# A change to a kernel

A Trainium2 kernel in raw Bass. Each change is traced through the code before it is run; then its result is given, and at the end why.

## The inputs

From the reference program:

~~~python
kernel_name = 'mk_sandwich_d1_jaxref_r8_1efdc5'
~~~

The reference program's inputs, by name, type and shape:

~~~text
L0_attn_in_sequence_bwc: float32 [2, 2048, 128]
L0_attn_projection_1nck: float32 [1, 16, 128, 8]
L0_attn_halves: float32 [16, 28]
L0_attn_diagonals_nk: float32 [16, 8]
L0_attn_mixer_w: float32 [128, 128]
L0_attn_mixer_b: float32 [128]
L0_ffn_gate_w: float32 [8, 128]
L0_ffn_beta: float32 [8]
L0_ffn_gate_proj_w: float32 [8, 128, 256]
L0_ffn_up_proj_w: float32 [8, 128, 256]
L0_ffn_down_proj_w: float32 [8, 256, 128]
L0_ffn_shared_gate_w: float32 [1, 128, 256]
L0_ffn_shared_up_w: float32 [1, 128, 256]
L0_ffn_shared_down_w: float32 [1, 256, 128]
~~~

## The kernel

This version passes the check below. Parts that the changes do not touch are left out, as marked.

~~~python
from contextlib import ExitStack
import concourse.bass as bass
from concourse import mybir
F32 = mybir.dt.float32
F32R = mybir.dt.float32r
BF16 = mybir.dt.bfloat16
I32 = mybir.dt.int32
U32 = mybir.dt.uint32
ALU = mybir.AluOpType
ACT = mybir.ActivationFunctionType
AX = mybir.AxisListType
P = 128
G = 4
EPS = 1e-5
TOPK = 2
def build_sandwich(nc, x, proj, halves, diag, mixer_w, mixer_b, gate_w, beta,
                   wg, wu, wd, sg, su, sd, out):
    B, W, C = x.shape
    H, K = diag.shape
    E, _, M = wg.shape
    MC = M // P
    TPB = W // P
    QS = TPB // G
    STEPS = B * QS
    TILES = B * TPB
    T = B * W
    assert C == P and H * K == P and B == 2 and TOPK * M == 4 * P and STEPS == E
    REGION = T + P
    XN, W0, W1, DEST, ID, PS = 0, P, P + 1, P + 2, P + 3, P + 4
    SENT_ROW = P + 4
    ROW = 2 * P + 4
    ALL_ROWS = E * REGION
    UNROLL = 12
    FIRST = (T + (E - 1) * (P - 1)) // P
    SECOND = FIRST
    SLOTS = FIRST + SECOND
    EARLY = 5
    LATE = FIRST - UNROLL
    assert (EARLY * G * P - E * (P - 1)) // P >= UNROLL
    NOWHERE = ALL_ROWS + P
    SENT = 16 * G
    RING = 24
    GROUPS = -(-SLOTS // UNROLL)
    x_v = x.rearrange("b (p j) c -> p b j c", p=P)
    out_v = out.rearrange("b (p j) c -> p b j c", p=P)
    with ExitStack() as ctx:
        def sb(name, shape, dt=F32):
            return ctx.enter_context(nc.sbuf_tensor(name, shape, dt))
        def sem(name):
            return ctx.enter_context(nc.semaphore(name))
        low_d = nc.dram_tensor("lower_rows", [ALL_ROWS + P, SENT_ROW], F32).ap()
        high_d = nc.dram_tensor("higher_rows", [ALL_ROWS + P, ROW], F32).ap()
        res_d = nc.dram_tensor("token_results", [T, C], F32).ap()
        res_v = res_d.rearrange("(p t) c -> p t c", p=P)
        X = sb("X", [P, B, TPB, C])
        xnT = sb("xnT", [P, B, TPB * P])
        x1 = sb("x1", [P, B, TPB, C])
        DIRECT = STEPS - 2
        yshT = sb("yshT", [P, DIRECT, G * P])
        h_last = sb("h_last", [P, STEPS - DIRECT, MC, G * P])
        gu_f = sb("gu_f", [P, E + 1, 2 * M])
        down = sb("down", [P, E + 1, MC, C])
        down_nmean = sb("down_nmean", [P, E + 1, MC])
        warm = sb("warm", [P, G * P], BF16)
        ident = sb("ident", [P, P])
# ... lines 66 to 73 left out
        bias_hi = sb("bias_hi", [2, C], F32R)
        bias_2 = sb("bias_2", [2, C], F32R)
        iota_r = sb("iota_r", [1, SECOND])
        upto = sb("upto", [1, E, E])
        regbase = sb("regbase", [P, TOPK * E])
        mhalf = sb("mhalf", [P, 2, G])
        table_in = sb("table_in", [P, G])
        empty_row = sb("empty_row", [P, ROW])
        eps_col = sb("eps_col", [P, 1])
        root = [sb(f"root{u}", [P, G]) for u in range(2)]
        guess = [sb(f"guess{u}", [P, G]) for u in range(2)]
        guess2 = [sb(f"guess2_{u}", [P, G]) for u in range(2)]
        Wc = sb("Wc", [P, H, K])
        WT = sb("WT", [P, P])
        mix = sb("mix", [P, C])
        mixT = sb("mixT", [P, C])
        mixb = sb("mixb", [P, 1])
        ucomp = sb("ucomp", [P, K])
        dcomp = sb("dcomp", [P, 1])
        ubig = sb("ubig", [P, P])
        udiag = sb("udiag", [P, P])
        iddiag = sb("iddiag", [P, P])
        metric = sb("metric", [P, P])
        LT = sb("LT", [P, P])
# ... lines 98 to 111 left out
        sumsq = [sb(f"sumsq{u}", [P, G]) for u in range(2)]
        vpe = [sb(f"vpe_{u}", [P, 2, G]) for u in range(2)]
        rstd = [sb(f"rstd_{u}", [P, 2, G]) for u in range(2)]
# ... lines 115 to 122 left out
        hT = [[X[:, i // QS, i % QS * G:(i % QS + 1) * G, :].rearrange("p i c -> p (i c)"),
               xnT[:, i // QS, i % QS * G * P:(i % QS + 1) * G * P]] for i in range(DIRECT)]
# ... lines 125 to 162 left out
        COPIES = 6
        AHEAD = 4
        BEHIND = 3
# ... lines 166 to 171 left out
        junk = [work[:, 1 + u].rearrange("p v (i c) -> p (v i) c", c=C) for u in range(2)]
        first_y = X
        bank = [ctx.enter_context(nc.psum_tensor(f"bank{i}", [P, 512], F32)) for i in range(8)]
# ... lines 175 to 182 left out
        ubigT_ps = bank[0][:, 0:P]
        warm_ps = bank[2]
        attn_ps = [bank[i % 2] for i in range(STEPS)]
        xT_ps = ysh_ps = bank[2]
        lg_ps = bank[3][:, 0:G * E].rearrange("p (i e) -> p i e", i=G)
        pre_ps = bank[3][:, 128:128 + (G + 1) * TOPK * E].rearrange("p (i e) -> p i e", i=G + 1)
        gate_ps = [bank[4], bank[6]]
        up_ps = [bank[5], bank[7]]
        slot_ps = [bank[n] for n in (1, 3, 4, 5, 6, 7, 0, 2)]
        z_ps = bank + bank[0:1]
        x_in = [sem(f"x_in{n}") for n in range(STEPS)]
        attn_w_in = sem("attn_w_in")
        metric_in = sem("metric_in")
        router_w_in = sem("router_w_in")
        shared_in = sem("shared_in")
        gu_in = sem("gu_in")
        down_in = sem("down_in")
        zeroed = sem("zeroed")
        pool_chain = sem("pool_chain")
# ... lines 202 to 268 left out
        slot_hid = sem("slot_hid")
        y_mm = sem("y_mm")
        first_done = sem("first_done")
        first_landed = sem("first_landed")
        sum2_done = sem("sum2_done")
        store_out = [sem(f"store_out{v}") for v in range(RING)]
        y_in = [sem(f"y_in{n}") for n in range(STEPS)]
        units = [(n, 0, G) for n in range(STEPS - 1)] + [(STEPS - 1, 0, G // 2), (STEPS - 1, G // 2, G // 2)]
        UNITS = len(units)
        ROOT = 5
        root_done = sem("root_done")
        newton_c = sem("newton_c")
        z_mm = sem("z_mm")
        sumsq4_done = sem("sumsq4_done")
        ln4_c = sem("ln4_c")
        sum_done = sem("sum_done")
        out_sent = sem("out_sent")
        block = ctx.enter_context(nc.Block())
        def after(eng, s, value):
            if not isinstance(value, int) or value > 0:
                eng.wait_ge(s, value)
        def ring(r):
            return r % RING
        def uses(v):
            return len(range(v, SLOTS, RING))
        def group(j):
            return slice(j * UNROLL, min((j + 1) * UNROLL, SLOTS))
        def length(j):
            return min(UNROLL, SLOTS - j * UNROLL)
        def wait_tables(eng, j):
            if j == 0:
                eng.wait_ge(early_tables, 1)
            else:
                eng.wait_ge(expert_table, 1)
            if (j + 1) * UNROLL > FIRST:
                eng.wait_ge(second_tables, 1)
        def tiles(t, s):
            return t[:, s // QS, s % QS * G:(s % QS + 1) * G]
        def tile(t, s, i):
            return t[:, s // QS, s % QS * G + i, :]
        def bc(ap, axis, shape):
            return ap.unsqueeze(axis).to_broadcast(shape)
        @block.sync
        def _(sp):
            for s in range(QS):
                sp.dma_start(tiles(X, s), tiles(x_v, s)).then_inc(x_in[s], 16)
            sp.dma_start(Wc[:], proj[0].rearrange("n c k -> c n k")).then_inc(attn_w_in, 16)
            sp.dma_start(mix[:], mixer_w).then_inc(attn_w_in, 16)
            sp.dma_start(mixb[:], mixer_b.rearrange("(c a) -> c a", a=1), allow_slow_non_contiguous=True).then_inc(attn_w_in, 16)
            for s in range(QS, STEPS):
                sp.dma_start(tiles(X, s), tiles(x_v, s)).then_inc(x_in[s], 16)
            sp.dma_start(gw[:], gate_w).then_inc(router_w_in, 16)
            sp.dma_start(beta_bc[:], bc(beta, 0, [P, E])).then_inc(router_w_in, 16)
            sp.dma_start(gu_f[:, E, 0:M], sg[0]).then_inc(shared_in, 16)
            sp.dma_start(gu_f[:, E, M:2 * M], su[0]).then_inc(shared_in, 16)
            sp.dma_start(down[:, E, :, :], sd[0].rearrange("(a p) h -> p a h", p=P)).then_inc(shared_in, 16)
            sp.dma_start(gu_f[:, 0:E, 0:M], wg.rearrange("e h m -> h e m")).then_inc(gu_in, 16)
            sp.dma_start(gu_f[:, 0:E, M:2 * M], wu.rearrange("e h m -> h e m")).then_inc(gu_in, 16)
            for e in range(E):
                sp.dma_start(down[:, e, :, :], wd[e].rearrange("(a p) h -> p a h", p=P)).then_inc(down_in, 16)
            sp.wait_ge(route_consts, 1)
            sp.dma_start(low_d[ALL_ROWS:ALL_ROWS + P, :], empty_row[:, 0:SENT_ROW]).then_inc(empty_out, 16)
            sp.dma_start(high_d[ALL_ROWS:ALL_ROWS + P, :], empty_row[:]).then_inc(empty_out, 16)
            first_row = [sp.alloc_register(f"first_row{v}") for v in range(UNROLL)]
            def load(r):
                after(sp, store_out[ring(r)], r // RING * 16)
                row = sp.snap(first_row[r % UNROLL], min_val=0, max_val=ALL_ROWS)
                if r < FIRST:
                    sp.dma_start(rowt[ring(r)][:, 0:SENT_ROW], low_d[bass.ds(row, P), :]).then_inc(row_in[ring(r)], 16)
                else:
                    sp.dma_start(rowt[ring(r)][:, :], high_d[bass.ds(row, P), :]).then_inc(row_in[ring(r)], 16)
            sp.wait_ge(early_tables, 1)
            sp.wait_ge(rows_out[0], SENT * EARLY)
# ... lines 342 to 360 left out
                    sp.wait_ge(high_pads, 16 * (E - 1))
                if r >= FIRST:
                    b = r - FIRST
                    sp.wait_ge(first_landed, sp.value_load(need_i[0:1, b:b + 1], min_val=UNROLL, max_val=FIRST))
                load(r)
                if RING <= r < RING + E - 1:
                    e = E + 1 + r - RING
                    row = sp.snap(pad_at[e], min_val=0, max_val=ALL_ROWS)
                    sp.dma_start(high_d[bass.ds(row, P), :], empty_row[:]).then_inc(high_pads, 16)
            for v in range(RING):
                sp.wait_ge(store_out[v], 16 * uses(v))
            for s in range(STEPS):
                sp.dma_start(tiles(first_y, s)[:, 0:G // 2], res_v[:, s * G:s * G + G // 2, :]).then_inc(y_in[s], 16)
            for n, (s, at, count) in enumerate(units):
                sp.wait_ge(sum_done, n + 1)
                sp.dma_start(tiles(out_v, s)[:, at:at + count], tiles(first_y, s)[:, at:at + count]).then_inc(out_sent, 16)
            sp.wait_ge(out_sent, 16 * UNITS)
        @block.gpsimd
        def _(gp):
            done = [0]
            def link(ins):
                done[0] += 1
                ins.then_inc(pool_chain, 1)
                gp.wait_ge(pool_chain, done[0])
            nc.gpsimd.memset(mhalf[:], -0.5)
            nc.gpsimd.memset(ucomp[:], 0.0).then_inc(zeroed, 1)
# ... lines 387 to 390 left out
            nc.gpsimd.tensor_scalar(lower[:], ident[0:2, 0:1], 1.0, None, ALU.subtract)
            nc.gpsimd.tensor_scalar(centre[:], ident[:], 1.0 / P, None, ALU.subtract).then_inc(consts, 1)
            link(nc.gpsimd.memset(headmask[:], 1.0))
            link(nc.gpsimd.affine_select(out=headmask[:], in_=headmask[:], compare_op=ALU.is_ge, fill=0.0,
# ... lines 395 to 413 left out
            def ln1(s):
                gp.wait_ge(mv1_done, s + 1)
                nc.gpsimd.tensor_scalar(nmean1[:, s, :], mv1[:, s, :, 0], -1.0, None, ALU.mult)
                gp.wait_ge(vpe1_done, s + 1)
                link(nc.gpsimd.tensor_tensor(rstd1[:, s, :], vpe1[:, s, :], mhalf[:, 0, :], ALU.pow))
                nc.gpsimd.tensor_tensor(shift1[:, s, :], nmean1[:, s, :], rstd1[:, s, :],
                                        ALU.mult).then_inc(ln1_done, 1)
            for s in range(QS):
                ln1(s)
            gp.wait_ge(metric_in, 16 * K)
            nc.gpsimd.tensor_tensor(ubig[:].rearrange("p (h k) -> p h k", h=H),
                                    bc(ucomp[:], 1, [P, H, K]), headmask[:], ALU.mult).then_inc(metric_ready, 1)
            link(nc.gpsimd.tensor_scalar(iddiag[:], ident[:], dcomp[:], None, ALU.mult))
            gp.wait_ge(metric_ready, 1)
            nc.gpsimd.tensor_tensor(udiag[:], ubig[:], iddiag[:], ALU.add).then_inc(metric_ready, 1)
            ln1(QS)
# ... lines 430 to 440 left out
            def powers(i, lo=0, hi=2):
                u = i % 2
                if lo == 0:
                    gp.wait_ge(vpe3_done, i + 1)
                    after(gp, xt_done, (i - 1) * G)
                if hi == 2:
                    gp.wait_ge(vpe2_done, i + 2)
                    after(gp, x1_done, i * G)
                ins = nc.gpsimd.tensor_tensor(rstd[u][:, lo:hi, :], vpe[u][:, lo:hi, :], mhalf[:, lo:hi, :], ALU.pow)
# ... lines 450 to 453 left out
            def scatter(i):
                gp.wait_ge(src_done, i + 1)
                for n in range(G):
                    nc.gpsimd.indirect_dma_start(
                        low_d, bass.IndirectOffsetOnAxis(ap=slot[i][:, n:n + 1], axis=0),
                        src[i][:, n, :], None).then_inc(rows_out[i >= EARLY], 16)
            powers(-1, lo=1)
            ln1(QS + 2)
# ... lines 462 to 468 left out
            def landed(r):
                gp.wait_ge(store_out[ring(r)], 16 * (r // RING + 1))
                gp.sem_inc(first_landed, 1)
            for r in range(FIRST):
                gp.wait_ge(first_done, r + 1)
                nc.gpsimd.indirect_dma_start(
                    high_d, bass.IndirectOffsetOnAxis(ap=rowt[ring(r)][:, DEST:DEST + 1].bitcast(U32), axis=0),
                    rowt[ring(r)][:, :], None, bounds_check=ALL_ROWS - 1, oob_is_err=False
                ).then_inc(store_out[ring(r)], 16)
                if r >= 3:
                    landed(r - 3)
            for r in range(FIRST - 3, FIRST):
                landed(r)
            for r in range(FIRST, SLOTS):
                gp.wait_ge(sum2_done, r - FIRST + 1)
                nc.gpsimd.indirect_dma_start(
                    res_d, bass.IndirectOffsetOnAxis(ap=rowt[ring(r)][:, ID:ID + 1].bitcast(U32), axis=0),
                    rowt[ring(r)][:, PS:PS + P], None, bounds_check=T - 1, oob_is_err=False
                ).then_inc(store_out[ring(r)], 16)
            for n, (s, at, count) in enumerate(units[:ROOT]):
                u = n % 2
                after(gp, sum_done, n - 1)
                gp.wait_ge(sumsq4_done, n + 1)
                nc.gpsimd.tensor_scalar(vpe[u][:, 1, 0:count], sumsq[u][:, 0:count], 1.0 / P, EPS, ALU.mult,
                                        ALU.add).then_inc(ln4_c, 1)
                gp.wait_ge(ln4_c, 2 * n + 1)
                nc.gpsimd.tensor_tensor(rstd[u][:, 1, 0:count], vpe[u][:, 1, 0:count], mhalf[:, 0, 0:count],
                                        ALU.pow).then_inc(ln4_c, 1)
        @block.scalar
        def _(act):
            act.wait_ge(zeroed, 1)
            nc.scalar.activation(table_in[:], mhalf[:, 0, :], ACT.Silu)
            act.dma_start(dcomp[:], diag.rearrange("h (k a) -> (h k) a", a=1),
                          allow_slow_non_contiguous=True).then_inc(metric_in, 16)
            off = 0
            for k in range(K - 1):
                act.dma_start(ucomp[k:P:K, k + 1:K], halves[:, off:off + K - 1 - k],
                              allow_slow_non_contiguous=True).then_inc(metric_in, 16)
                off += K - 1 - k
            def normalise(s, first, last):
                if first == 0:
                    act.wait_ge(ln1_done, s + 1)
                    after(act, gram_tr, s - 3)
                for i in range(first, last):
                    nc.scalar.activation(xn[s % 4][:, i, :], tile(X, s, i), ACT.Identity, bias=shift1[:, s, i:i + 1],
                                         scale=rstd1[:, s, i:i + 1]).then_inc(xn_done, 1)
            def weight_copy(n, dst, of):
                act.wait_ge(prep_mm, n)
                nc.scalar.activation(dst[:], of, ACT.Copy).then_inc(prep_sb, 1)
            def gram_copy(b):
                act.wait_ge(gram_done, b + 1)
                nc.scalar.activation(S_sb[b][:], S_ps[b], ACT.Copy).then_inc(chain_sb[b], 1)
            def chain_copy(b, n, dst):
                act.wait_ge(chain_mm[b], n)
                nc.scalar.activation(dst[b][:], chain_ps[b], ACT.Copy).then_inc(chain_sb[b], 1)
            def LT_copy():
                act.wait_ge(LT_mm, 1)
                nc.scalar.activation(LT[:], LT_ps, ACT.Copy).then_inc(LT_sb, 1)
            def squares(i):
                act.wait_ge(attn_mm, i + 1)
                after(act, vpe2_done, i - 1)
                for n in range(G):
                    last = nc.scalar.activation(junk[i % 2][:, n, :], attn_ps[i][:, n * P:(n + 1) * P], ACT.Square,
                                                accum_out=sumsq[i % 2][:, n:n + 1])
                last.then_inc(sumsq_done, 1)
            def xT_copy(i):
                act.wait_ge(xT_tr, i + 1)
                after(act, gu_mm, (i - 1) * MC)
                nc.scalar.activation(xT[i % 2][:], xT_ps[:, :], ACT.Copy).then_inc(xT_sb, 1)
            def tanh(i):
                act.wait_ge(lgb_done, i + 1)
                after(act, prob_c, (i - 1) * 2)
                nc.scalar.activation(th[i % 2][:], lg_ps, ACT.Tanh, scale=0.5).then_inc(th_done, 1)
            def silu(i, a):
                act.wait_ge(gu_mm, i * MC + a + 1)
                after(act, hid_done, (i - 1) * MC + a + 1)
                nc.scalar.activation(silT[a][:], gate_ps[a][:, :], ACT.Silu).then_inc(silu_done, 1)
            def ysh_copy(i):
                act.wait_ge(ysh_mm, i + 1)
                nc.scalar.activation(yshT[:, i, :], ysh_ps[:, :], ACT.Copy).then_inc(ysh_done, 1)
            def centre_down(e, n):
                for a in range(MC):
                    last = nc.scalar.activation(down_junk[:, a, :], down[:, e, a, :], ACT.Copy, scale=-1.0 / C,
                                                accum_out=down_nmean[:, e, a:a + 1])
                last.then_inc(down_c, 1)
                act.wait_ge(down_c, 2 * n + 1)
                for a in range(MC):
                    last = nc.scalar.activation(down[:, e, a, :], down[:, e, a, :], ACT.Identity,
                                                bias=down_nmean[:, e, a:a + 1])
                last.then_inc(down_c, 1)
            def row_copy(r):
                act.wait_ge(rowT_tr, r + 1)
                after(act, slot_mm, r - 5)
                nc.scalar.activation(xTr[r % 6][:], slot_ps[r % 8][:, 0:P], ACT.Copy).then_inc(xTr_done, 1)
            gate_of = [act.alloc_register(f"gate_of{v}") for v in range(UNROLL)]
            def gate_experts(j):
                wait_tables(act, j)
                act.reg_load(gate_of[0:length(j)], exp_i[0:1, group(j)])
            def weight_copy_of(r):
                at = 0
                e = act.snap(gate_of[r % UNROLL], min_val=0, max_val=E - 1)
                nc.scalar.activation(wcur[r % COPIES][:, at:at + M],
                                     gu_f[:, bass.ds(e, 1), at:at + M].rearrange("p a m -> p (a m)"),
                                     ACT.Copy).then_inc(act_cur, 1)
# ... lines 573 to 631 left out
            def routed(r):
                if r < SLOTS:
                    act.wait_ge(slot_mm, r + 1)
                    after(act, slot_hid, r - 3)
                    nc.scalar.activation(sgate[r % 4], slot_ps[r % 8][:, 0:M], ACT.Silu).then_inc(slot_silu, 1)
                if r + BEHIND < SLOTS:
                    row_copy(r + BEHIND)
                if r + AHEAD < SLOTS:
                    if (r + AHEAD) % UNROLL == 0:
                        gate_experts((r + AHEAD) // UNROLL)
                    weight_copy_of(r + AHEAD)
            ysh_copy(DIRECT - 1)
            row_copy(2)
            for r in range(SLOTS):
                routed(r)
            for v in range(RING):
                act.wait_ge(store_out[v], 16 * uses(v))
            for s in range(STEPS):
                act.dma_start(tiles(first_y, s)[:, G // 2:G], res_v[:, s * G + G // 2:(s + 1) * G, :]).then_inc(y_in[s], 16)
            act.wait_ge(route_consts, 1)
            nc.scalar.activation(table_in[:, 0:1], eps_col[:], ACT.Sqrt, scale=1.0)
            for n, (s, at, count) in enumerate(units):
                u = n % 2
                act.wait_ge(z_mm, n + 1)
                after(act, ln4_c, min(n - 1, ROOT) * 2)
                if n >= ROOT + 2:
                    act.wait_ge(newton_c, (n - 1 - ROOT) * 4)
                for i in range(count):
                    last = nc.scalar.activation(junk[u][:, i, :], z_ps[n][:, i * P:(i + 1) * P], ACT.Square,
                                                accum_out=sumsq[u][:, i:i + 1])
                last.then_inc(sumsq4_done, 1)
                if n >= ROOT:
                    act.wait_ge(sumsq4_done, n + 1)
                    nc.scalar.activation(root[u][:, 0:count], sumsq[u][:, 0:count], ACT.Sqrt, bias=eps_col[:],
                                         scale=1.0 / P).then_inc(root_done, 1)
        @block.vector
        def _(dve):
            def stats1(s):
                dve.wait_ge(x_in[s], 16)
                for i in range(G):
                    nc.vector.bn_stats(st1[s % 2][:, i, :], tile(X, s, i)).then_inc(st1_w, 1)
                for i in range(G):
                    dve.wait_ge(st1_w, s * G + i + 1)
                    last = nc.vector.bn_aggr(mv1[:, s, i, :], st1[s % 2][:, i, :])
                last.then_inc(mv1_done, 1)
                dve.wait_ge(mv1_done, s + 1)
                nc.vector.tensor_scalar(vpe1[:, s, :], mv1[:, s, :, 1], EPS, None, ALU.add).then_inc(vpe1_done, 1)
            def xnT_copy(s):
                dve.wait_ge(gram_tr, s + 1)
                nc.vector.tensor_copy(xnT[:, s // QS, s % QS * G * P:(s % QS + 1) * G * P],
                                      xnT_ps[s % 2][:, :]).then_inc(xnT_done, 1)
            def head_blocks(b):
                dve.wait_ge(chain_mm[b], 2)
                nc.vector.tensor_tensor(Gm[b][:], chain_ps[b], headmask[:].rearrange("p h k -> p (h k)"),
                                        ALU.mult).then_inc(chain_sb[b], 1)
# ... lines 687 to 706 left out
            def second_power(i):
                if i < 2:
                    dve.wait_ge(rstd2_done, i + 1)
                else:
                    dve.wait_ge(rstd3_done, i)
            def variance2(i):
                dve.wait_ge(sumsq_done, i + 1)
                if i >= 2:
                    second_power(i - 2)
                nc.vector.tensor_scalar(vpe[(i - 1) % 2][:, 1, :], sumsq[i % 2][:], 1.0 / P, EPS, ALU.mult,
                                        ALU.add).then_inc(vpe2_done, 1)
            def residual(i):
# ... lines 719 to 724 left out
                for n in range(G):
                    dve.wait_ge(x1_done, i * G + n + 1)
                    nc.vector.bn_stats(st3[i % 2][:, n, :], tile(x1, i, n)).then_inc(st3_w, 1)
                for n in range(G):
                    dve.wait_ge(st3_w, i * G + n + 1)
# ... lines 730 to 734 left out
            def normalise(i):
                dve.wait_ge(rstd3_done, i + 1)
                for n in range(G):
                    nc.vector.tensor_scalar(src[i][:, n, XN:XN + P], tile(x1, i, n), mv3[i % 2][:, n, 0:1],
                                            rstd[i % 2][:, 0, n:n + 1], ALU.subtract, ALU.mult).then_inc(xt_done, 1)
            def choose(i):
                CH = 4
                def link(ins, n):
                    ins.then_inc(choose_c, 1)
                    dve.wait_ge(choose_c, i * CH + n)
# ... lines 745 to 780 left out
            def hidden(i, a):
                dve.wait_ge(silu_done, i * MC + a + 1)
                nc.vector.tensor_tensor(hT[i][a], silT[a][:], up_ps[a][:, :], ALU.mult).then_inc(hid_done, 1)
            def early_counts():
                nc.vector.tensor_tensor(cnti[0][:], carry[0:1, 0:E], regbase[0:1, 0:E], ALU.subtract).then_inc(early_c, 1)
            def early_ends():
                n = [1]
                def link(ins):
                    n[0] += 1
                    ins.then_inc(early_c, 1)
                    dve.wait_ge(early_c, n[0])
# ... lines 792 to 800 left out
                def link(ins):
                    n[0] += 1
                    ins.then_inc(early_c, 1)
                    dve.wait_ge(early_c, n[0])
# ... lines 805 to 816 left out
            def last_counts():
                nc.vector.tensor_copy(pad_row[:], carry[0:1, :]).then_inc(pad_ready, 1)
                nc.vector.scalar_tensor_tensor(out=cnti[2][:], in0=carry[0:1, E:2 * E], scalar=float(P - 1),
                                               in1=regbase[0:1, E:2 * E], op0=ALU.add, op1=ALU.subtract).then_inc(tab2_c, 1)
                nc.vector.scalar_tensor_tensor(out=cnti[1][:], in0=carry[0:1, 0:E], scalar=float(P - 1),
                                               in1=regbase[0:1, 0:E], op0=ALU.add, op1=ALU.subtract).then_inc(tab_c, 1)
# ... lines 823 to 858 left out
            def second_part(n):
                dve.wait_ge(tab2_c, n + 1)
                if n == 0:
                    ins = nc.vector.tensor_scalar(nrows_i[2][:], cnti[2][:], 7, 7, ALU.logical_shift_right,
                                                  ALU.logical_shift_left)
                elif n == 1:
                    ins = nc.vector.tensor_copy(nrows[2][:], nrows_i[2][:])
                elif n == 2:
                    ins = nc.vector.tensor_tensor(ends8[2][:], upto[:], bc(nrows[2][:], 1, [1, E, E]), ALU.mult)
                elif n == 3:
                    nc.vector.tensor_scalar(step_of[3][:], nrows[2][:], -1.0, float(REGION), ALU.mult, ALU.add)
                    ins = nc.vector.tensor_reduce(ends[2][:], ends8[2][:], axis=AX.X, op=ALU.add)
                elif n == 4:
                    ins = nc.vector.tensor_tensor(past2[:], bc(iota_r[:], 2, [1, SECOND, E]),
                                                  bc(ends[2][:], 1, [1, SECOND, E]), ALU.is_ge)
                elif n == 5:
                    ins = nc.vector.tensor_tensor(past2_s[:], past2[:], bc(step_of[3][:], 1, [1, SECOND, E]), ALU.mult)
                elif n == 6:
                    dve.wait_ge(tab_c, 4)
                    ins = nc.vector.tensor_tensor(past2_n[:], past2[:], bc(left[:], 1, [1, SECOND, E]), ALU.mult)
                elif n == 7:
                    ins = nc.vector.tensor_reduce(row2_f[:], past2_s[:], axis=AX.X, op=ALU.add)
                elif n == 8:
                    ins = nc.vector.tensor_reduce(need_f[:], past2_n[:], axis=AX.X, op=ALU.add)
                elif n == 9:
                    ins = nc.vector.tensor_reduce(exp2_f[:], past2[:], axis=AX.X, op=ALU.add)
                elif n == 10:
                    nc.vector.tensor_scalar(need_i[:], need_f[:], 1.0 / P, float(UNROLL), ALU.mult, ALU.add)
                    ins = nc.vector.tensor_tensor(row2_g[:], row2_f[:], iota_r[:], ALU.add)
                elif n == 11:
                    nc.vector.tensor_scalar(exp_i[:, FIRST:SLOTS], exp2_f[:], float(E - 1), None, ALU.min)
                    nc.vector.tensor_scalar(row_i[:, FIRST:SLOTS], row2_g[:], float(ALL_ROWS), None,
                                            ALU.min).then_inc(second_tables, 1)
                    return
                ins.then_inc(tab2_c, 1)
            up_of = [dve.alloc_register(f"up_of{v}") for v in range(UNROLL)]
            def up_experts(j):
                wait_tables(dve, j)
                dve.reg_load(up_of[0:length(j)], exp_i[0:1, group(j)])
            def up_copy(r):
                e = dve.snap(up_of[r % UNROLL], min_val=0, max_val=E - 1)
                nc.vector.tensor_copy(wcur[r % COPIES][:, M:2 * M],
                                      gu_f[:, bass.ds(e, 1), M:2 * M].rearrange("p a m -> p (a m)")).then_inc(dve_cur, 1)
# ... lines 902 to 948 left out
            def first_sum(r):
                row = rowt[ring(r)]
                nc.vector.tensor_scalar(row[:, PS:PS + P], slot_ps[r % 8][:, 0:C], row[:, W0:W0 + 1], None,
                                        ALU.mult).then_inc(first_done, 1)
            def second_sum(r):
                row = rowt[ring(r)]
                nc.vector.scalar_tensor_tensor(out=row[:, PS:PS + P], in0=slot_ps[r % 8][:, 0:C], scalar=row[:, W1:W1 + 1],
                                               in1=row[:, PS:PS + P], op0=ALU.mult, op1=ALU.add).then_inc(sum2_done, 1)
            def routed(r):
                if r < SLOTS:
                    dve.wait_ge(slot_silu, r + 1)
                    after(dve, y_mm, r - 5)
                    nc.vector.tensor_tensor(hid[r % 6], sgate[r % 4], slot_ps[r % 8][:, M:2 * M],
                                            ALU.mult).then_inc(slot_hid, 1)
                if r + AHEAD < SLOTS:
                    if (r + AHEAD) % UNROLL == 0:
                        up_experts((r + AHEAD) // UNROLL)
                    up_copy(r + AHEAD)
                if BEHIND <= r < SLOTS + BEHIND:
                    n = r - BEHIND
                    dve.wait_ge(y_mm, n + 1)
                    if n < FIRST:
                        first_sum(n)
                    else:
                        second_sum(n)
                if r < 12:
                    second_part(r)
            for r in range(SLOTS + BEHIND):
                routed(r)
            for n in range(UNITS + 3):
                if n >= 3:
                    m = n - 3
                    s, at, count = units[m]
                    u = m % 2
                    if m < ROOT:
                        dve.wait_ge(ln4_c, m * 2 + 2)
                    else:
                        at_c = (m - ROOT) * 4
                        dve.wait_ge(sumsq4_done, m + 1)
                        nc.vector.tensor_scalar(vpe[u][:, 1, 0:count], sumsq[u][:, 0:count], -0.5 / P, -0.5 * EPS, ALU.mult,
                                                ALU.add)
                        dve.wait_ge(root_done, m - ROOT + 1)
                        nc.vector.reciprocal(guess[u][:, 0:count], root[u][:, 0:count]).then_inc(newton_c, 1)
                        dve.wait_ge(newton_c, at_c + 1)
                        nc.vector.tensor_tensor(guess2[u][:, 0:count], guess[u][:, 0:count], guess[u][:, 0:count],
                                                ALU.mult).then_inc(newton_c, 1)
                        dve.wait_ge(newton_c, at_c + 2)
                        nc.vector.tensor_tensor(guess2[u][:, 0:count], guess2[u][:, 0:count], vpe[u][:, 1, 0:count],
                                                ALU.mult).then_inc(newton_c, 1)
                        dve.wait_ge(newton_c, at_c + 3)
                        nc.vector.scalar_tensor_tensor(
                            out=rstd[u][:, 1, 0:count], in0=guess2[u][:, 0:count], scalar=1.5, in1=guess[u][:, 0:count],
                            op0=ALU.add, op1=ALU.mult).then_inc(newton_c, 1)
                        dve.wait_ge(newton_c, at_c + 4)
                    for i in range(count):
                        last = nc.vector.scalar_tensor_tensor(
                            out=tile(first_y, s, at + i), in0=z_ps[m][:, i * P:(i + 1) * P],
                            scalar=rstd[u][:, 1, i:i + 1], in1=tile(x1, s, at + i), op0=ALU.mult, op1=ALU.add)
                    last.then_inc(sum_done, 1)
        @block.tensor
        def _(pe):
            mm = nc.tensor.matmul
            Wf = Wc[:].rearrange("p h k -> p (h k)")
            def warm_up(n):
                for _ in range(n):
                    mm(warm_ps[:, :], warm[:, 0:P], warm[:], start=True, stop=True)
            def weights():
                pe.wait_ge(attn_w_in, 48)
                nc.tensor.transpose(WT_ps, Wf, ident[:]).then_inc(prep_mm, 1)
                mm(mixT_ps, mix[:], centre[:], start=True, stop=True).then_inc(prep_mm, 1)
                mm(bias_ps, mixb[:].to_broadcast([P, 2]), centre[:], start=True, stop=True).then_inc(prep_mm, 1)
            def router_weights():
                pe.wait_ge(router_w_in, 32)
                nc.tensor.transpose(gwT_ps, gw[:], ident[0:E, 0:E]).then_inc(prep_mm, 1)
            def gram(s):
                b = s // QS
                for i in range(G):
                    pe.wait_ge(xn_done, s * G + i + 1)
                    last = mm(S_ps[b], xn[s % 4][:, i, :], xn[s % 4][:, i, :], start=s % QS == 0 and i == 0,
                              stop=i == G - 1, skip_group_check=True)
                    if s % QS == QS - 1 and i == G - 1:
                        last.then_inc(gram_done, 1)
                    if i == 0:
                        after(pe, xnT_done, s - 1)
                    last = nc.tensor.transpose(xnT_ps[s % 2][:, i * P:(i + 1) * P], xn[s % 4][:, i, :], ident[:])
                last.then_inc(gram_tr, 1)
            def link(b, n, left, right):
                pe.wait_ge(chain_sb[b], n)
                mm(chain_ps[b], left, right, start=True, stop=True).then_inc(chain_mm[b], 1)
            def metric_T():
                pe.wait_ge(metric_ready, 1)
                nc.tensor.transpose(ubigT_ps, ubig[:], ident[:]).then_inc(ubigT_mm, 1)
            def metric_W():
                pe.wait_ge(metric_ready, 3)
                pe.wait_ge(prep_sb, 1)
                mm(LT_ps, metric[:], WT[:], start=True, stop=True).then_inc(LT_mm, 1)
            def attention(i):
                b = i // QS
# ... lines 1047 to 1081 left out
            def rows_T(i):
                for n in range(G):
                    pe.wait_ge(xt_done, i * G + n + 1)
                    if n == 0:
                        after(pe, xT_sb, i)
                        after(pe, ysh_done, i - 3)
                    last = nc.tensor.transpose(xT_ps[:, n * P:(n + 1) * P], src[i][:, n, XN:XN + P], ident[:])
                last.then_inc(xT_tr, 1)
            def logits(i):
                pe.wait_ge(xT_sb, i + 1)
                after(pe, place_c, i * 3)
                for n in range(G):
                    last = mm(lg_ps[:, n, :], xT[i % 2][:, n * P:(n + 1) * P], gwT[:], start=True, stop=True)
                last.then_inc(logits_mm, 1)
            def prefix(i):
                pe.wait_ge(mask_done, i + 1)
                pe.wait_ge(th_done, i + 1)
                mm(pre_ps, below[:], mask[:], start=True, stop=False)
                for n in range(G):
                    last = mm(pre_ps[:, n + 1:G + 1, :], ones_b[:], bc(mask[:, n, :], 1, [P, G - n, TOPK * E]),
                              start=False, stop=n == G - 1)
                last.then_inc(prefix_mm, 1)
# ... lines 1104 to 1119 left out
            def shared_down(i):
                if i == 0:
                    pe.wait_ge(down_c, 2)
                pe.wait_ge(hid_done, (i + 1) * MC)
                pe.wait_ge(xT_sb, min(i + 4, STEPS))
                after(pe, ysh_done, i)
                for a in range(MC):
                    last = mm(ysh_ps[:, :], down[:, E, a, :], hT[i][a], start=a == 0, stop=a == MC - 1)
                last.then_inc(ysh_mm, 1)
# ... lines 1129 to 1164 left out
            def row_T(r):
                pe.wait_ge(row_in[ring(r)], r // RING * 16 + 16)
                if r == 2:
                    pe.wait_ge(hid_done, STEPS * MC)
                if r == 7:
                    pe.wait_ge(ysh_done, DIRECT)
                if r >= 8:
                    after(pe, first_done, min(r - 7, FIRST))
                    after(pe, sum2_done, r - 7 - FIRST)
                nc.tensor.transpose(slot_ps[r % 8][:, 0:P], rowt[ring(r)][:, XN:XN + P], ident[:]).then_inc(rowT_tr, 1)
            shared(STEPS - 1, 0, 0)
            shared(STEPS - 1, 0, 1)
# ... lines 1177 to 1183 left out
            def expert(r):
                return bass.ds(pe.snap(experts[r // UNROLL % 2][r % UNROLL], min_val=0, max_val=E - 1), 1)
            def load_experts(j):
                wait_tables(pe, j)
                pe.reg_load(experts[j % 2][0:length(j)], exp_i[0:1, group(j)])
            def routed(r):
                v = r % UNROLL
                if r < SLOTS:
                    pe.wait_ge(xTr_done, r + 1)
                    pe.wait_ge(act_cur, r + 1)
                    pe.wait_ge(dve_cur, r + 1)
                    for n in range(2 * MC):
                        last = mm(slot_ps[r % 8][:, n * P:(n + 1) * P], wcur[r % COPIES][:, n * P:(n + 1) * P],
                                  xTr[r % 6][:], start=True, stop=True)
                    last.then_inc(slot_mm, 1)
                if v == 10 and r // UNROLL + 1 < GROUPS:
                    load_experts(r // UNROLL + 1)
                if r + BEHIND < SLOTS:
                    row_T(r + BEHIND)
                if r >= BEHIND:
                    n = r - BEHIND
                    e = expert(n)
                    pe.wait_ge(slot_hid, n + 1)
                    for a in range(MC):
                        last = mm(slot_ps[n % 8][:, 0:C], hid[n % 6][:, a * P:(a + 1) * P], down[:, e, a, :], start=a == 0,
                                  stop=a == MC - 1)
                    last.then_inc(y_mm, 1)
            shared_down(DIRECT - 1)
            load_experts(0)
            pe.wait_ge(down_c, 2 * (E + 1))
            row_T(2)
            for r in range(SLOTS + BEHIND):
                routed(r)
            pe.wait_ge(ysh_done, DIRECT)
            pe.wait_ge(slot_hid, SLOTS)
            pe.wait_ge(sum2_done, SECOND)
            def add(n, of, start, stop):
                s, at, count = units[n]
                return mm(z_ps[n][:, 0:count * P], ident[:],
                          tiles(of, s)[:, at:at + count].rearrange("p i c -> p (i c)"), start=start, stop=stop,
                          skip_group_check=True)
            def add_shared(n):
                s, at, count = units[n]
                for i in range(at, at + count):
                    part = z_ps[n][:, (i - at) * P:(i - at + 1) * P]
                    if s < DIRECT:
                        mm(part, yshT[:, s, i * P:(i + 1) * P], ident[:], start=i == at, stop=False,
                           skip_group_check=True)
                        continue
                    for a in range(MC):
                        mm(part, hT[s][a][:, i * P:(i + 1) * P], down[:, E, a, :], start=i == at and a == 0,
                           stop=False, skip_group_check=True)
            for n in range(STEPS):
                add_shared(n)
            for n, (s, at, count) in enumerate(units):
                if n == STEPS:
                    pe.wait_ge(sum_done, 1)
                    add_shared(n)
                pe.wait_ge(y_in[s], 32)
                add(n, first_y, False, True).then_inc(z_mm, 1)
_INS = ["L0_attn_in_sequence_bwc", "L0_attn_projection_1nck", "L0_attn_halves", "L0_attn_diagonals_nk",
        "L0_attn_mixer_w", "L0_attn_mixer_b", "L0_ffn_gate_w", "L0_ffn_beta", "L0_ffn_gate_proj_w",
        "L0_ffn_up_proj_w", "L0_ffn_down_proj_w", "L0_ffn_shared_gate_w", "L0_ffn_shared_up_w",
        "L0_ffn_shared_down_w"]
def kernel(**inputs):
    import numpy as np
    import concourse.bacc as bacc
    from concourse.bass_utils import run_bass_kernel_spmd
    nc = bacc.Bacc("TRN2", target_bir_lowering=False, num_devices=1)
    arrays, args = {}, []
    for name in _INS:
        a = np.ascontiguousarray(inputs[name])
        arrays[f"in_{name}"] = a
        args.append(nc.dram_tensor(f"in_{name}", a.shape, mybir.dt.from_np(a.dtype), kind="ExternalInput").ap())
    shape = inputs[_INS[0]].shape
    args.append(nc.dram_tensor("out_0", shape, F32, kind="ExternalOutput").ap())
# ... lines 1260 to 1263 left out
~~~

## The check

Each version is built for the chip and then run in the instruction-level simulator with its race detector on. The run must end, and the outputs must be finite and agree with the reference within bounds. A version can fail by a data race, a semaphore race, a deadlock, NaN or inf, wrong values, a read of memory that it has not written, or a refusal by the build. The simulator fills memory that was never written with NaN and refuses most reads of bytes that still belong to an earlier tile.

## Change 1, to the kernel above

~~~diff
--- before.py
+++ after.py
@@ -80,9 +80,8 @@
         table_in = sb("table_in", [P, G])
         empty_row = sb("empty_row", [P, ROW])
         eps_col = sb("eps_col", [P, 1])
-        root = [sb(f"root{u}", [P, G]) for u in range(2)]
-        guess = [sb(f"guess{u}", [P, G]) for u in range(2)]
-        guess2 = [sb(f"guess2_{u}", [P, G]) for u in range(2)]
+        sumsq4, vpe4, rstd4, root4, guess4, guess5 = (
+            sb(name, [P, STEPS, G]) for name in ("sumsq4", "vpe4", "rstd4", "root4", "guess4", "guess5"))
         Wc = sb("Wc", [P, H, K])
         WT = sb("WT", [P, P])
         mix = sb("mix", [P, C])
@@ -189,7 +188,7 @@
         gate_ps = [bank[4], bank[6]]
         up_ps = [bank[5], bank[7]]
         slot_ps = [bank[n] for n in (1, 3, 4, 5, 6, 7, 0, 2)]
-        z_ps = bank + bank[0:1]
+        z_ps = bank
         x_in = [sem(f"x_in{n}") for n in range(STEPS)]
         attn_w_in = sem("attn_w_in")
         metric_in = sem("metric_in")
@@ -275,7 +274,8 @@
         y_in = [sem(f"y_in{n}") for n in range(STEPS)]
         units = [(n, 0, G) for n in range(STEPS - 1)] + [(STEPS - 1, 0, G // 2), (STEPS - 1, G // 2, G // 2)]
         UNITS = len(units)
-        ROOT = 5
+        ROOT = 7
+        SHARED_LOADS = 4
         root_done = sem("root_done")
         newton_c = sem("newton_c")
         z_mm = sem("z_mm")
@@ -367,10 +367,11 @@
                     e = E + 1 + r - RING
                     row = sp.snap(pad_at[e], min_val=0, max_val=ALL_ROWS)
                     sp.dma_start(high_d[bass.ds(row, P), :], empty_row[:]).then_inc(high_pads, 16)
-            for v in range(RING):
-                sp.wait_ge(store_out[v], 16 * uses(v))
+            for r in range(SLOTS - RING, SLOTS):
+                sp.wait_ge(store_out[ring(r)], 16 * uses(ring(r)))
             for s in range(STEPS):
-                sp.dma_start(tiles(first_y, s)[:, 0:G // 2], res_v[:, s * G:s * G + G // 2, :]).then_inc(y_in[s], 16)
+                count = G // 2 if s < SHARED_LOADS else G
+                sp.dma_start(tiles(first_y, s)[:, 0:count], res_v[:, s * G:s * G + count, :]).then_inc(y_in[s], 16)
             for n, (s, at, count) in enumerate(units):
                 sp.wait_ge(sum_done, n + 1)
                 sp.dma_start(tiles(out_v, s)[:, at:at + count], tiles(first_y, s)[:, at:at + count]).then_inc(out_sent, 16)
@@ -486,14 +487,11 @@
                     rowt[ring(r)][:, PS:PS + P], None, bounds_check=T - 1, oob_is_err=False
                 ).then_inc(store_out[ring(r)], 16)
             for n, (s, at, count) in enumerate(units[:ROOT]):
-                u = n % 2
-                after(gp, sum_done, n - 1)
                 gp.wait_ge(sumsq4_done, n + 1)
-                nc.gpsimd.tensor_scalar(vpe[u][:, 1, 0:count], sumsq[u][:, 0:count], 1.0 / P, EPS, ALU.mult,
+                nc.gpsimd.tensor_scalar(vpe4[:, s, :], sumsq4[:, s, :], 1.0 / P, EPS, ALU.mult,
                                         ALU.add).then_inc(ln4_c, 1)
                 gp.wait_ge(ln4_c, 2 * n + 1)
-                nc.gpsimd.tensor_tensor(rstd[u][:, 1, 0:count], vpe[u][:, 1, 0:count], mhalf[:, 0, 0:count],
-                                        ALU.pow).then_inc(ln4_c, 1)
+                nc.gpsimd.tensor_tensor(rstd4[:, s, :], vpe4[:, s, :], mhalf[:, 0, :], ALU.pow).then_inc(ln4_c, 1)
         @block.scalar
         def _(act):
             act.wait_ge(zeroed, 1)
@@ -644,25 +642,22 @@
             row_copy(2)
             for r in range(SLOTS):
                 routed(r)
-            for v in range(RING):
-                act.wait_ge(store_out[v], 16 * uses(v))
-            for s in range(STEPS):
-                act.dma_start(tiles(first_y, s)[:, G // 2:G], res_v[:, s * G + G // 2:(s + 1) * G, :]).then_inc(y_in[s], 16)
             act.wait_ge(route_consts, 1)
             nc.scalar.activation(table_in[:, 0:1], eps_col[:], ACT.Sqrt, scale=1.0)
+            for r in range(SLOTS - RING, SLOTS):
+                act.wait_ge(store_out[ring(r)], 16 * uses(ring(r)))
+            for s in range(SHARED_LOADS):
+                act.dma_start(tiles(first_y, s)[:, G // 2:G], res_v[:, s * G + G // 2:(s + 1) * G, :]).then_inc(y_in[s], 16)
             for n, (s, at, count) in enumerate(units):
-                u = n % 2
-                act.wait_ge(z_mm, n + 1)
-                after(act, ln4_c, min(n - 1, ROOT) * 2)
-                if n >= ROOT + 2:
-                    act.wait_ge(newton_c, (n - 1 - ROOT) * 4)
-                for i in range(count):
-                    last = nc.scalar.activation(junk[u][:, i, :], z_ps[n][:, i * P:(i + 1) * P], ACT.Square,
-                                                accum_out=sumsq[u][:, i:i + 1])
+                act.wait_ge(z_mm, s + 1)
+                after(act, sumsq4_done, n - 1)
+                for i in range(at, at + count):
+                    last = nc.scalar.activation(junk[n % 2][:, i, :], z_ps[s][:, i * P:(i + 1) * P], ACT.Square,
+                                                accum_out=sumsq4[:, s, i:i + 1])
                 last.then_inc(sumsq4_done, 1)
                 if n >= ROOT:
                     act.wait_ge(sumsq4_done, n + 1)
-                    nc.scalar.activation(root[u][:, 0:count], sumsq[u][:, 0:count], ACT.Sqrt, bias=eps_col[:],
+                    nc.scalar.activation(root4[:, s, at:at + count], sumsq4[:, s, at:at + count], ACT.Sqrt, bias=eps_col[:],
                                          scale=1.0 / P).then_inc(root_done, 1)
         @block.vector
         def _(dve):
@@ -975,36 +970,29 @@
                     second_part(r)
             for r in range(SLOTS + BEHIND):
                 routed(r)
-            for n in range(UNITS + 3):
-                if n >= 3:
-                    m = n - 3
-                    s, at, count = units[m]
-                    u = m % 2
-                    if m < ROOT:
-                        dve.wait_ge(ln4_c, m * 2 + 2)
-                    else:
-                        at_c = (m - ROOT) * 4
-                        dve.wait_ge(sumsq4_done, m + 1)
-                        nc.vector.tensor_scalar(vpe[u][:, 1, 0:count], sumsq[u][:, 0:count], -0.5 / P, -0.5 * EPS, ALU.mult,
-                                                ALU.add)
-                        dve.wait_ge(root_done, m - ROOT + 1)
-                        nc.vector.reciprocal(guess[u][:, 0:count], root[u][:, 0:count]).then_inc(newton_c, 1)
-                        dve.wait_ge(newton_c, at_c + 1)
-                        nc.vector.tensor_tensor(guess2[u][:, 0:count], guess[u][:, 0:count], guess[u][:, 0:count],
-                                                ALU.mult).then_inc(newton_c, 1)
-                        dve.wait_ge(newton_c, at_c + 2)
-                        nc.vector.tensor_tensor(guess2[u][:, 0:count], guess2[u][:, 0:count], vpe[u][:, 1, 0:count],
-                                                ALU.mult).then_inc(newton_c, 1)
-                        dve.wait_ge(newton_c, at_c + 3)
-                        nc.vector.scalar_tensor_tensor(
-                            out=rstd[u][:, 1, 0:count], in0=guess2[u][:, 0:count], scalar=1.5, in1=guess[u][:, 0:count],
-                            op0=ALU.add, op1=ALU.mult).then_inc(newton_c, 1)
-                        dve.wait_ge(newton_c, at_c + 4)
-                    for i in range(count):
-                        last = nc.vector.scalar_tensor_tensor(
-                            out=tile(first_y, s, at + i), in0=z_ps[m][:, i * P:(i + 1) * P],
-                            scalar=rstd[u][:, 1, i:i + 1], in1=tile(x1, s, at + i), op0=ALU.mult, op1=ALU.add)
-                    last.then_inc(sum_done, 1)
+            for n, (s, at, count) in enumerate(units):
+                part = (slice(None), s, slice(at, at + count))
+                if n < ROOT:
+                    dve.wait_ge(ln4_c, n * 2 + 2)
+                else:
+                    at_c = (n - ROOT) * 4
+                    dve.wait_ge(sumsq4_done, n + 1)
+                    nc.vector.tensor_scalar(vpe4[part], sumsq4[part], -0.5 / P, -0.5 * EPS, ALU.mult, ALU.add)
+                    dve.wait_ge(root_done, n - ROOT + 1)
+                    nc.vector.reciprocal(guess4[part], root4[part]).then_inc(newton_c, 1)
+                    dve.wait_ge(newton_c, at_c + 1)
+                    nc.vector.tensor_tensor(guess5[part], guess4[part], guess4[part], ALU.mult).then_inc(newton_c, 1)
+                    dve.wait_ge(newton_c, at_c + 2)
+                    nc.vector.tensor_tensor(guess5[part], guess5[part], vpe4[part], ALU.mult).then_inc(newton_c, 1)
+                    dve.wait_ge(newton_c, at_c + 3)
+                    nc.vector.scalar_tensor_tensor(out=rstd4[part], in0=guess5[part], scalar=1.5, in1=guess4[part],
+                                                   op0=ALU.add, op1=ALU.mult).then_inc(newton_c, 1)
+                    dve.wait_ge(newton_c, at_c + 4)
+                for i in range(at, at + count):
+                    last = nc.vector.scalar_tensor_tensor(
+                        out=tile(first_y, s, i), in0=z_ps[s][:, i * P:(i + 1) * P],
+                        scalar=rstd4[:, s, i:i + 1], in1=tile(x1, s, i), op0=ALU.mult, op1=ALU.add)
+                last.then_inc(sum_done, 1)
         @block.tensor
         def _(pe):
             mm = nc.tensor.matmul
@@ -1217,30 +1205,26 @@
             pe.wait_ge(ysh_done, DIRECT)
             pe.wait_ge(slot_hid, SLOTS)
             pe.wait_ge(sum2_done, SECOND)
-            def add(n, of, start, stop):
-                s, at, count = units[n]
-                return mm(z_ps[n][:, 0:count * P], ident[:],
-                          tiles(of, s)[:, at:at + count].rearrange("p i c -> p (i c)"), start=start, stop=stop,
-                          skip_group_check=True)
-            def add_shared(n):
-                s, at, count = units[n]
-                for i in range(at, at + count):
-                    part = z_ps[n][:, (i - at) * P:(i - at + 1) * P]
+            def add_results(s):
+                pe.wait_ge(y_in[s], 32 if s < SHARED_LOADS else 16)
+                mm(z_ps[s][:, :], ident[:], tiles(first_y, s).rearrange("p i c -> p (i c)"), start=False, stop=True,
+                   skip_group_check=True).then_inc(z_mm, 1)
+            def add_shared(s):
+                for i in range(G):
+                    part = z_ps[s][:, i * P:(i + 1) * P]
                     if s < DIRECT:
-                        mm(part, yshT[:, s, i * P:(i + 1) * P], ident[:], start=i == at, stop=False,
+                        mm(part, yshT[:, s, i * P:(i + 1) * P], ident[:], start=i == 0, stop=False,
                            skip_group_check=True)
                         continue
                     for a in range(MC):
-                        mm(part, hT[s][a][:, i * P:(i + 1) * P], down[:, E, a, :], start=i == at and a == 0,
+                        mm(part, hT[s][a][:, i * P:(i + 1) * P], down[:, E, a, :], start=i == 0 and a == 0,
                            stop=False, skip_group_check=True)
-            for n in range(STEPS):
-                add_shared(n)
-            for n, (s, at, count) in enumerate(units):
-                if n == STEPS:
-                    pe.wait_ge(sum_done, 1)
-                    add_shared(n)
-                pe.wait_ge(y_in[s], 32)
-                add(n, first_y, False, True).then_inc(z_mm, 1)
+            for s in range(DIRECT):
+                add_shared(s)
+            for s in range(STEPS):
+                add_results(s)
+                if s + DIRECT < STEPS:
+                    add_shared(s + DIRECT)
 _INS = ["L0_attn_in_sequence_bwc", "L0_attn_projection_1nck", "L0_attn_halves", "L0_attn_diagonals_nk",
         "L0_attn_mixer_w", "L0_attn_mixer_b", "L0_ffn_gate_w", "L0_ffn_beta", "L0_ffn_gate_proj_w",
         "L0_ffn_up_proj_w", "L0_ffn_down_proj_w", "L0_ffn_shared_gate_w", "L0_ffn_shared_up_w",
~~~

### Trace

**Step 1. Hunks in order.** Sizes: `TOPK * M == 4 * P` gives M=256 and MC=2. The body uses `STEPS == E`, `B == 2` and eight banks for `range(STEPS)`, so STEPS=8, QS=4, TPB=16, T=4096. FIRST=(4096+7·127)//128=38, SLOTS=76, RING=24, DIRECT=6, UNITS=9.
- Buffers: `root`, `guess` and `guess2` go; six `[P, STEPS, G]` tensors arrive.
- `z_ps`: nine entries become the eight banks.
- ROOT goes from 5 to 7; `SHARED_LOADS = 4` is new.
- SP: order of the `store_out` waits; tiles 4..7 load whole.
- Pool: indexes by step; the `sum_done` wait goes.
- ACT: the Sqrt warm-up moves before the waits; only four half loads remain; squares use `z_ps[s]`.
- DVE: the tail loop works on `part` slices.
- PE: `add_results` and `add_shared` per step; the last two `add_shared` are interleaved; the `sum_done` wait goes.

**Step 2. Space and names.** Each new tensor is 8·4·4=128 bytes per partition, 768 in all, against 96 removed. Growth is 672 bytes, so no total is formed. `sumsq`, `vpe` and `rstd` remain declared for the earlier phases. A printed use of the deleted names outside the tail does not exist; the omitted lines cannot be searched.

**Step 3. `store_out` waits.** `range(SLOTS - RING, SLOTS)` is 52..75, so `ring(r)` runs 4..23 and then 0..3, covering every ring once. `uses(0)`=4 (0, 24, 48, 72) and `uses(4)`=3 (4, 28, 52), the final counts. Every result scatter has landed before a load reads `res_d`.

**Step 4. Load counts.** For s=0, SP loads columns 0..1 and ACT 2..3, giving `y_in[0]`=32. For s=4 and s=7, SP alone loads 0..3, giving 16. The wait `32 if s < SHARED_LOADS else 16` asks for the full count each time. Could SP now overwrite bytes of tiles 4..7 that someone still reads? `hT[4][0]` and `hT[5][0]` lie in X, and their reader is `shared_down` on PE. The last result scatter waits for `sum2_done`, which follows `y_mm`, issued by PE after `shared_down(DIRECT - 1)`. The waits on `store_out` therefore cover it. Tiles 6 and 7 have their hidden rows in `h_last`.

**Step 5. PE accumulation.** For s=0 the matmul at i=0 has `start=True` and clears bank 0's bits; i=1..3 overwrite disjoint columns; `add_results(0)` adds over all 512 columns. For s=6, i=0 a=0 starts, a=1 adds, and i=1 a=0 finds clear bits and overwrites. Bank 6 is built after `add_results(0)` and bank 7 after `add_results(1)`, both before their own additions. The Trainium skill's PSUM page describes exactly this use of one `first_mm` per bank. Old users of the banks are closed by `ysh_done`, `slot_hid` at 76 and `sum2_done` at 38. The dropped `sum_done` wait only guarded the reuse of bank 0, which no longer occurs.

**Step 6. Semaphore trips.** `z_mm` reaches s+1 after step s. ACT unit 0 waits 1, unit 4 waits 5, units 7 and 8 both wait 8. Pool does n=0..6: `ln4_c` becomes 2n+1, then 2n+2, and DVE waits `n * 2 + 2`, ending at 14. Units 7 and 8 have `at_c`=0 and 4, with `root_done` 1 and 2. `newton_c` ends at 8. Every wait has an increment and no cycle is seen.

**Step 7. Tail statistics.** Is anything overwritten early now that Pool has no `sum_done` wait? Each unit has its own slice of `sumsq4`, `vpe4` and `rstd4`, so there is no reuse. `junk[n % 2]` is reused two units later, and `after(act, sumsq4_done, n - 1)` means unit n-2 has completed. Unit 8 writes `sumsq4[:, 7, 2:4]`, which unit 7 does not read. `vpe4[part]` is written before the reciprocal on DVE, and the wait for `at_c + 1` follows that later instruction before `vpe4` is used. The value is 1.5 - 0.5·(var+eps)·guess², times guess: the right Newton step.

**Step 8. ACT warm-up.** `table_in` and `eps_col` are used after `route_consts`. All Silu work is already issued on this in-order queue, so the earlier Sqrt changes no operand.

**Step 9. Bank 7 in units 7 and 8.** Formerly unit 7 read `bank[7]` and unit 8 read `bank[0]`. Now both read `z_ps[7]`, which is `bank[7]`, columns 0..255 and 256..511. ACT, unit 7: squares columns 0..255, raises `sumsq4_done` to 8, then Sqrt raises `root_done` to 1. It goes on to unit 8 with `act.wait_ge(z_mm, s + 1)`, already 8, and `sumsq4_done` ≥ 7, already met. Two Squares then read bank 7. DVE, unit 7: waits `sumsq4_done` ≥ 8 and `root_done` ≥ 1, runs its Newton chain, then reads `z_ps[7][:, 0:128]` and `[:, 128:256]`.

Does any wait order the DVE reads with ACT's unit 8 Squares? DVE waits `sumsq4_done` ≥ 9 only in unit 8, after both reads. ACT waits on nothing DVE raises: the old waits on `newton_c` are gone and no `sum_done` is on this queue. So two engines read one bank in all four quadrants unordered. The Trainium skill's PSUM page counts ScalarE-read against VectorE-read on one bank and quadrant as a collision, at disjoint columns too, with wrong data for the readers. The Newton chain of four small operations may or may not outlast two 128-column Squares; no line makes it do so.

**Step 10. Other banks.** For n=0..6, DVE reads bank n only after `ln4_c`, which follows ACT's squares of that bank, and PE has finished with it. Output stores wait on `sum_done` n+1. These close.

**Step 11. Weighing.** The one open fault is the unordered ACT/DVE pair on bank 7. Loads, counts, accumulation and Newton values hold. The forecast is a PSUM bank conflict reported as a race; the doubt is whether the detector counts two reads, or only those that overlap in time.

Verdict before the run: it fails with a data race (chance of passing: 35 in 100).

### Result

The version failed with a data race.

~~~text
PsumBankConflict: PSUM bank conflict (core 0): DVE READ(bank7) and the earlier Activation READ(bank7) both use PSUM bank 7, partitions 0-31, and nothing orders them: the earlier instruction is Activation instruction #426 and engine DVE is only synchronized with Activation instructions through #424.
Prior Instruction I-3372 : ACT Activation out=[dt.float32@work_set+896:[[2560, 128], [1, 128]], dt.float32@sumsq4_set+31:[[32, 128], [1, 1]]] in=[dt.float32@bank7_set+384:[[512, 128], [1, 128]], 0, 1, 0] func=ActivationFunctionType.Square  update:S[sumsq4_done]++1
Current Instruction I-5442 : DVE TensorScalarPtr wait:S[newton_c]>=4 out=[dt.float32@X_set+3584:[[4096, 128], [1, 128]]] in=[dt.float32@bank7_set:[[512, 128], [1, 128]], dt.float32@rstd4_set+28:[[32, 128], [1, 1]], dt.float32@x1_set+3584:[[4096, 128], [1, 128]]] op0=AluOpType.mult reverse0=False op1=AluOpType.add reverse1=False apply_transpose=False is_tensor_scalar_addr=False is_scalar_tensor_tensor=True is_tensor_tensor_scan=False negate_second_output=False 
~~~

## Trying a fix

Step 9 found this. ACT #426 is unit 8's second Square (`sumsq4_set+31`), and the DVE read writing `X_set+3584` is unit 7's first; #424 is unit 7's Sqrt. ACT needs `sum_done` at 8 before unit 8; making DVE wait for ACT instead would merge the split.

~~~diff
--- before.py
+++ after.py
@@ -652,4 +652,6 @@
                 act.wait_ge(z_mm, s + 1)
                 after(act, sumsq4_done, n - 1)
+                if n == STEPS:
+                    act.wait_ge(sum_done, n)
                 for i in range(at, at + count):
                     last = nc.scalar.activation(junk[n % 2][:, i, :], z_ps[s][:, i * P:(i + 1) * P], ACT.Square,
~~~

`sum_done` reaches 8 with unit 7's last DVE read, so unit 8's Squares follow both reads; DVE's unit 8 already waits for `sumsq4_done` at 9. From ACT, unit 7 needs only increments raised before the new wait, so no cycle forms, and the ninth `sum_done` comes after it. Banks 0 to 6 serve one unit each. The message comes from the last pair of units, leaving little room for a hidden fault beyond unit 8 and the output comparison. Chance of passing: 93 in 100.

The patched version passed the check.

The pass confirms that ordering unit 8's Squares behind unit 7's DVE reads clears the conflict, with no deadlock and outputs within bounds; it was not run on a chip. The patch cures the fault and adds only that order. It gives up the overlap of those Squares with unit 7's Newton chain and bank reads. The hunks passed together, and no run tested one alone. The printed tail shows no other place to mend.

## Why change 1 failed

ScalarE and VectorE may not access one PSUM bank in the same quadrant unordered, two reads at disjoint columns included. The rule comes from the message, and the Trainium skill's PSUM page states it too. Before the change unit 8 used bank 0, refilled only after `sum_done` ≥ 1, so the last two units never shared a bank. A chip would be harmed if the reads overlap: the page measures wrong data there. Whether they overlap here was not run.

The trace in hindsight. Step 9 decided it: its finding that ACT waits on nothing DVE raises holds, and so does its pair on bank 7. Step 7 holds on `junk`: `after(act, sumsq4_done, n - 1)` does cover its reuse two units later. The result settles the doubt of step 11: the checker counts two unordered reads of one bank by different engines in the same quadrant, at disjoint columns, as a conflict. The pass of the patched version bears out step 11's view that this pair was the one open fault. Step 2 rested partly on left-out lines, as it said.

To carry over. When a change lets two work units share one PSUM bank that separate banks held before, check that waits order every two accesses by different engines among TensorE, ScalarE and VectorE to the same quadrant of that bank, reads against reads and disjoint columns included.
